# Regrouping the routed batches into three sorted groups, with a deeper accumulator ring

A Trainium2 kernel in raw Bass, reviewed for correctness before it was run.

## The reference

~~~python
import numpy as np
import jax
import jax.numpy as jnp
def _softmax(x, axis=-1):
    return jax.nn.softmax(x, axis=axis)
def _gelu(x):
    return jax.nn.gelu(x, approximate=True)
def _silu(x):
    return jax.nn.silu(x)
def _sigmoid(x):
    return jax.nn.sigmoid(x)
def _layernorm(x, axis=-1, eps=1e-05):
    m = jnp.mean(x, axis=axis, keepdims=True)
    v = jnp.var(x, axis=axis, keepdims=True)
    return (x - m) / jnp.sqrt(v + eps)
def _scatter_add(tgt, idx, src, axis=0):
    return tgt.at[idx].add(src)
def _segment_sum(src, seg, n):
    return jax.ops.segment_sum(src, seg, n)
kernel_name = 'mk_seq_postln_d1_jaxref_r8_7b682f'
def setup_inputs(seed: int=0):
    np.random.seed(seed)
    _w = jnp.asarray
    def _L0_attn_setup():
        import jax, jax.numpy as jnp
        import numpy as np
        D_MODEL = 128
        NUM_HEADS = 16
        D_K = D_MODEL // NUM_HEADS
        ROPE_THETA = 10000.0
        def _apply_rope(t):
            S, dk = (t.shape[-2], t.shape[-1])
            inv_freq = 1.0 / ROPE_THETA ** (jnp.arange(0, dk, 2) / dk)
            angles = jnp.outer(jnp.arange(S), inv_freq)
            cos = jnp.repeat(jnp.cos(angles), 2, axis=-1).astype(t.dtype)
            sin = jnp.repeat(jnp.sin(angles), 2, axis=-1).astype(t.dtype)
            t_even = t[..., 0::2]
            t_odd = t[..., 1::2]
            t_rot = jnp.stack([-t_odd, t_even], axis=-1).reshape(t.shape)
            return t * cos + t_rot * sin
        key = jax.random.key(seed)
        kx, kq, kk, kv, ko = jax.random.split(key, 5)
        B, S = (4, 256)
        std = (2.0 / (D_MODEL + D_MODEL)) ** 0.5
        def w(k):
            return jax.random.truncated_normal(k, -3.0, 3.0, (D_MODEL, D_MODEL), jnp.float32) * std
        return {'x': jax.random.normal(kx, (B, S, D_MODEL), jnp.float32), 'Wq': w(kq), 'Wk': w(kk), 'Wv': w(kv), 'Wo': w(ko)}
    _L0_attn_in = _L0_attn_setup()
    def _L0_ffn_setup():
        import jax, jax.numpy as jnp
        import numpy as np
        D, H, E, K, S = (128, 256, 8, 2, 1)
        B, L = (4, 256)
        key = jax.random.key(seed)
        ks = jax.random.split(key, 9)
        std = 0.02
        return {'x': jax.random.normal(ks[0], (B, L, D), dtype=jnp.float32), 'router_w': jax.random.normal(ks[1], (E, D), dtype=jnp.float32) * std, 'experts_bias': jnp.zeros((E,), dtype=jnp.float32), 'w1': jax.random.normal(ks[2], (E, D, H), dtype=jnp.float32) * std, 'w3': jax.random.normal(ks[3], (E, D, H), dtype=jnp.float32) * std, 'w2': jax.random.normal(ks[4], (E, H, D), dtype=jnp.float32) * std, 'sw1': jax.random.normal(ks[5], (S, D, H), dtype=jnp.float32) * std, 'sw3': jax.random.normal(ks[6], (S, D, H), dtype=jnp.float32) * std, 'sw2': jax.random.normal(ks[7], (S, H, D), dtype=jnp.float32) * std}
    _L0_ffn_in = _L0_ffn_setup()
    _d = {'L0_attn_x': _L0_attn_in['x'], 'L0_attn_Wq': _L0_attn_in['Wq'], 'L0_attn_Wk': _L0_attn_in['Wk'], 'L0_attn_Wv': _L0_attn_in['Wv'], 'L0_attn_Wo': _L0_attn_in['Wo'], 'L0_ffn_router_w': _L0_ffn_in['router_w'], 'L0_ffn_experts_bias': _L0_ffn_in['experts_bias'], 'L0_ffn_w1': _L0_ffn_in['w1'], 'L0_ffn_w3': _L0_ffn_in['w3'], 'L0_ffn_w2': _L0_ffn_in['w2'], 'L0_ffn_sw1': _L0_ffn_in['sw1'], 'L0_ffn_sw3': _L0_ffn_in['sw3'], 'L0_ffn_sw2': _L0_ffn_in['sw2']}
    _x0 = _d['L0_attn_x']
    _d['L0_attn_x'] = jax.random.normal(jax.random.fold_in(jax.random.key(seed), 1), (8, 512, 128), dtype=_x0.dtype)
    del _x0
    return _d
def reference(L0_attn_x, L0_attn_Wq, L0_attn_Wk, L0_attn_Wv, L0_attn_Wo, L0_ffn_router_w, L0_ffn_experts_bias, L0_ffn_w1, L0_ffn_w3, L0_ffn_w2, L0_ffn_sw1, L0_ffn_sw3, L0_ffn_sw2):
    def _L0_attn_ref(x, Wq, Wk, Wv, Wo):
        import jax, jax.numpy as jnp
        import numpy as np
        D_MODEL = 128
        NUM_HEADS = 16
        D_K = D_MODEL // NUM_HEADS
        ROPE_THETA = 10000.0
        def _apply_rope(t):
            S, dk = (t.shape[-2], t.shape[-1])
            inv_freq = 1.0 / ROPE_THETA ** (jnp.arange(0, dk, 2) / dk)
            angles = jnp.outer(jnp.arange(S), inv_freq)
            cos = jnp.repeat(jnp.cos(angles), 2, axis=-1).astype(t.dtype)
            sin = jnp.repeat(jnp.sin(angles), 2, axis=-1).astype(t.dtype)
            t_even = t[..., 0::2]
            t_odd = t[..., 1::2]
            t_rot = jnp.stack([-t_odd, t_even], axis=-1).reshape(t.shape)
            return t * cos + t_rot * sin
        B, S, D = x.shape
        H, dk = (NUM_HEADS, D_K)
        q = jnp.einsum('bsi,io->bso', x, Wq).reshape(B, S, H, dk).swapaxes(1, 2)
        k = jnp.einsum('bsi,io->bso', x, Wk).reshape(B, S, H, dk).swapaxes(1, 2)
        v = jnp.einsum('bsi,io->bso', x, Wv).reshape(B, S, H, dk).swapaxes(1, 2)
        q = _apply_rope(q)
        k = _apply_rope(k)
        scores = jnp.einsum('bhqd,bhkd->bhqk', q, k) / dk ** 0.5
        causal = jnp.tril(jnp.ones((S, S), dtype=bool))
        scores = jnp.where(causal, scores, -jnp.inf)
        attn = jax.nn.softmax(scores, axis=-1)
        out = jnp.einsum('bhqk,bhkd->bhqd', attn, v)
        out = out.swapaxes(1, 2).reshape(B, S, D)
        return jnp.einsum('bsi,io->bso', out, Wo)
    def _L0_ffn_ref(x, router_w, experts_bias, w1, w3, w2, sw1, sw3, sw2):
        import jax, jax.numpy as jnp
        import numpy as np
        D, H, E, K, S = (128, 256, 8, 2, 1)
        B, L = (4, 256)
        b, l, d = x.shape
        xf = x.reshape(-1, d)
        sg = jnp.einsum('td,sdh->tsh', xf, sw1)
        su = jnp.einsum('td,sdh->tsh', xf, sw3)
        shared_out = jnp.einsum('tsh,shd->td', jax.nn.silu(sg) * su, sw2)
        logits = xf @ router_w.T + experts_bias
        rw, sel = jax.lax.top_k(logits, K)
        rw = jax.nn.softmax(rw.astype(jnp.float32), axis=-1).astype(x.dtype)
        cw = (jax.nn.one_hot(sel, E, dtype=x.dtype) * rw[..., None]).sum(axis=1)
        g = jnp.einsum('td,edh->teh', xf, w1)
        u = jnp.einsum('td,edh->teh', xf, w3)
        eo = jax.nn.silu(g) * u
        moe_out = jnp.einsum('te,teh,ehd->td', cw, eo, w2)
        return (moe_out + shared_out).reshape(b, l, d)
    x = L0_attn_x
    x = _layernorm(x + _L0_attn_ref(x, L0_attn_Wq, L0_attn_Wk, L0_attn_Wv, L0_attn_Wo), axis=-1)
    x = _layernorm(x + _L0_ffn_ref(x, L0_ffn_router_w, L0_ffn_experts_bias, L0_ffn_w1, L0_ffn_w3, L0_ffn_w2, L0_ffn_sw1, L0_ffn_sw3, L0_ffn_sw2), axis=-1)
    return x
_drawn_inputs = setup_inputs
def setup_inputs(seed=0):
    import zlib
    import numpy as np
    out = dict(_drawn_inputs(seed))
    spreads = {'L0_ffn_experts_bias': (0.0, 0.8)}
    factors = {'L0_ffn_router_w': 8.0,
     'L0_ffn_w1': 8.0,
     'L0_ffn_w3': 8.0,
     'L0_ffn_w2': 8.0,
     'L0_ffn_sw1': 6.965,
     'L0_ffn_sw3': 6.879,
     'L0_ffn_sw2': 6.885}
    for name, (base, spread) in spreads.items():
        noise = np.random.default_rng([zlib.crc32(name.encode()), seed]).standard_normal(out[name].shape)
        drawn = base * np.exp(spread * noise) if base else spread * noise
        out[name] = jnp.asarray(drawn.astype(out[name].dtype))
    for name, factor in factors.items():
        out[name] = (out[name] * factor).astype(out[name].dtype)
    return out
~~~

## The kernel before

This version passed the check below.

Parts that the change does not touch are left out, as marked.

~~~python
from contextlib import ExitStack
import numpy as np
import concourse.bass as bass
from concourse import mybir
ALU = mybir.AluOpType
ACT = mybir.ActivationFunctionType
F32 = mybir.dt.float32
BF16 = mybir.dt.bfloat16
I32 = mybir.dt.int32
U32 = mybir.dt.uint32
AX_X = mybir.AxisListType.X
P = 128
NEG = -3.0e38
EPS = 1e-5
TWO_ONES = float(np.array([0x3F803F80], np.uint32).view(np.float32)[0])
SLOTS = [(0, 0), (0, 1), (1, 0), (1, 1), (0, 2), (2, 0)]
SORTED = [[0, 1], [2, 3], [4, 5], [6], [7]]
VALUES_AT, V_AT = 2.51, 3.53
PREVIOUS = [(3.03, "heads_T", 0), (4.64, "norm", 0), (5.05, "heads_T", 1), (5.57, "norm", 1), (7.66, "out_T", 0),
            (8.42, "out", 0), (8.0, "ln1_stats", 0), (8.57, "ln1", 0), (9.32, "x1_T", 0),
            (11.45, "router", 0), (12.18, "weights", 0)]
NEXT = [(5.04, "x_T", 0), (6.01, "project", 0), (6.95, "project", 1), (8.45, "rope", 0), (10.6, "rest", 0),
        (11.92, "low", 0)]
MAX_AT = [(24.28, 36.36, 37.18), (7.0, 16.32, 16.98)]
COUNT_AT, RANK_AT, SCATTER_AT, SCATTER_STEP = 12.6, 13.0, 13.6, 0.7
SHARED_AT, SHARED_STEP = 12.0, 2.4
ROUTED_AT, ROUTED_MARGIN = 28.0, 1.0
STEP_APART = 0.9
T_BEFORE, TANH_AFTER, GLU_AFTER, DOWN_AFTER, STORE_AFTER = 1.4, 0.4, 0.8, 1.5, 2.0
GATHER_AFTER, GATHER_STEP, COMBINE_AFTER = 4.0, 0.5, 2.0
def build_block(nc, x, wq, wk, wv, wo, cos, sin, ident, mask, router, bias, experts, consts, out):
    B, S, D = x.shape
    NE = experts.shape[0]
    E = NE - 1
    W = experts.shape[2]
    H = 16
    DK = D // H
    T = S // P
    SCALE = float(DK) ** -0.5
    KS = DK * len(SLOTS)
    KZ = 96
    KM = KZ + 3
    PER_PV = 4
    HH = H // 2
    MAX_UNITS = []
    for half in range(2):
        for i in range(T):
            stride = {0: 128, 1: 256, 2: 512, 3: 512}[i]
            n = S // stride
            MAX_UNITS += [(i, half * HH + h, n, stride) for h in range(0, HH, n)]
    NA = len(MAX_UNITS)
    NAH = NA // 2
    PAIR_UNITS = [[(0, 1, 0), (0, 3, 3 * P)], [(0, 0, 0)], [(1, 1, 0), (1, 3, 3 * P)], [(1, 0, 0)],
                  [(0, 2, 0), (1, 2, 2 * P)]]
    NU = len(PAIR_UNITS)
    NB = NU * (H // 2)
    GROUPS = H // PER_PV
    UPG = NB // GROUPS
    PRING = 2 * UPG
    group_of = {s: g for g, members in enumerate(SORTED) for s in members}
    TILES = [2 * len(members) * S // P + E - 1 for members in SORTED]
    NT = max(TILES)
    MOST = max(len(members) for members in SORTED) * T
    XQ = 4
    XRING, WRING, YRING, HRING, TRING = 3, 4, 4, 3, 3
    X1RING, ACCRING = 4, 5
    events = []
    def add(at, kind, *key):
        events.append((at, len(events), kind, key))
    def period(s):
        return NB * s
    for s in range(B):
        now = period(s)
        for v in range(NB):
            add(now + v, "scores", s, v)
        for g in range(GROUPS):
            add(now + VALUES_AT + UPG * (g + 1), "values", s, g)
        for at, kind, n in PREVIOUS:
            add(now + NB + at, kind, s, n)
        add(now + V_AT, "v", s, 0)
        for at, kind, n in NEXT:
            add(now - NB + at, kind, s, n)
        for half, (begin, end, rows) in enumerate(MAX_AT):
            start = now - NB if half == 0 else now
            for k in range(NAH):
                add(start + begin + (end - begin) * k / (NAH - 1), "max", s, NAH * half + k)
            add(start + rows, "max_rows", s, half)
        add(now - NB + 1.0, "load_x", s)
        add(now + NB + 0.5, "load_residual", s)
        add(now - NB + 12.5, "store_parts", s)
        add(now - NB + 20.5, "stack", s, 0)
        add(now - NB + 37.4, "maxima", s, 0)
        add(now + 0.7 if s > 0 else now - 19.0, "stack", s, 1)
        add(now + 17.2, "maxima", s, 1)
        for t in range(T):
            add(now + NB + SHARED_AT + SHARED_STEP * t, "step", "shared", s, t)
    begins = [period(members[-1] + 1) + ROUTED_AT for members in SORTED]
    begins.append(begins[-1] + TILES[-1])
    gathered_from = []
    for g, members in enumerate(SORTED):
        over = period(members[-1] + 1)
        add(over + COUNT_AT, "count", g)
        add(over + RANK_AT, "rank", g)
        n = 0
        for s in members:
            for t in range(T):
                for r in range(2):
                    add(over + SCATTER_AT + SCATTER_STEP * n, "scatter", g, s, t, r)
                    n += 1
        for q in range((TILES[g] + XQ - 1) // XQ):
            step = (begins[g + 1] - begins[g] - ROUTED_MARGIN) / TILES[g]
            at = begins[g] + step * XQ * (q - 2) if q > 2 else begins[g] - T_BEFORE - 1.0 + 0.01 * q
            add(at + 0.2, "load_rows", g, q)
        for k in range(TILES[g]):
            step = (begins[g + 1] - begins[g] - ROUTED_MARGIN) / TILES[g]
            at = begins[g] + step * k
            add(at, "step", "routed", g, k)
            add(max(at - step * (WRING - 1) + 0.3, over + RANK_AT + 0.5 + 0.01 * k), "weight", g, k)
            last_at = at
        n = 0
        for s in members:
            begin = last_at + GATHER_AFTER + GATHER_STEP * n
            for t in range(T):
                for r in range(2):
                    add(last_at + GATHER_AFTER + GATHER_STEP * n, "gather", g, s, t, r)
                    n += 1
            end = last_at + GATHER_AFTER + GATHER_STEP * n
            add(end + COMBINE_AFTER, "combine", s)
            add(end + COMBINE_AFTER + 1.0, "ln2_stats", s)
            add(end + COMBINE_AFTER + 2.0, "ln2", s)
            add(end + COMBINE_AFTER + 3.0, "out_rows", s)
    steps, last_at = [], None
    for at, _, kind, key in sorted(events):
        if kind == "step":
            last_at = at if last_at is None else max(at, last_at + STEP_APART)
            steps.append((last_at, key))
    for i, (at, key) in enumerate(steps):
        if key[0] == "routed":
            add(at - T_BEFORE, "T", *key[1:])
        add(at, "gate", i)
        add(at + TANH_AFTER, "tanh", i)
        add(at + GLU_AFTER, "glu", i)
        add(at + DOWN_AFTER, "down", i)
        add(at + STORE_AFTER, "shared_rows" if key[0] == "shared" else "store_rows", i)
    STEP = [key for _, key in steps]
    step_of = {key: i for i, key in enumerate(STEP)}
    order = [(kind, key) for _, _, kind, key in sorted(events) if kind != "step"]
    pv_use, m_use, xy_use, weight_use, rows_use, routed_use, shared_use = {}, {}, {}, {}, {}, {}, {}
    for kind, key in order:
        if kind in ("x_T", "v", "values", "max_rows", "out_T", "out", "x1_T"):
            pv_use[(kind, *key)] = len(pv_use)
        if kind == "project":
            for n in range(2):
                m_use[(kind, *key, n)] = len(m_use)
        if kind == "max":
            m_use[(kind, *key)] = len(m_use)
        if kind == "heads_T":
            for n in range(2):
                m_use[(kind, *key, n)] = len(m_use)
        if kind in ("router", "count", "rank", "T", "down"):
            xy_use[(kind, *key)] = len(xy_use)
        if kind == "weight":
            weight_use[key] = len(weight_use)
        if kind == "load_rows":
            rows_use[key] = len(rows_use)
        if kind == "T":
            routed_use[key] = len(routed_use)
    for i, key in enumerate(STEP):
        if key[0] == "shared":
            shared_use[i] = len(shared_use)
    weight_step = [step_of[("routed", *key)] for key in weight_use]
    rows_key = list(rows_use)
    routed_key = list(routed_use)
    with ExitStack() as ctx:
        def sb(name, shape, dt=F32):
            return ctx.enter_context(nc.sbuf_tensor(name, shape, dt))
        def sem(name):
            return ctx.enter_context(nc.semaphore(name))
        wq_sb = sb("wq_sb", [P, D]); wk_sb = sb("wk_sb", [P, D]); wv_sb = sb("wv_sb", [P, D])
        wo_sb = sb("wo_sb", [P, D])
        wqr_sb = sb("wqr_sb", [P, D]); wkr_sb = sb("wkr_sb", [P, D])
        cos_sb = sb("cos_sb", [P, S]); sin_sb = sb("sin_sb", [P, S])
        ident_sb = sb("ident_sb", [P, P]); mask_f = sb("mask_f", [P, P])
        ident_bf = sb("ident_bf", [P, P], BF16); mask_bf = sb("mask_bf", [P, P], BF16)
        bias_sb = sb("bias_sb", [P, E]); router_sb = sb("router_sb", [P, E])
        consts_sb = sb("consts_sb", [P, consts.shape[1]])
        minus_half = sb("minus_half", [P, T]); zeros = sb("zeros", [P, D])
        x_t = sb("x_t", [P, T, D]); x_r = sb("x_r", [P, T, D]); xT = sb("xT", [P, S])
        qk = sb("qk", [P, 2, S]); rest = sb("rest", [P, 2, S])
        parts = sb("parts", [P, 3, 2, S], BF16)
        stack = sb("stack", [KM, 2, H, S], BF16)
        va = sb("va", [P, T, H, 32])
        negmax = sb("negmax", [P, H, T]); mrest = sb("mrest", [HH * T, P])
        mparts = sb("mparts", [HH * T, 3, P], BF16)
        probs = sb("probs", [P, PRING, S])
        ot = sb("ot", [P, GROUPS, S]); rden = sb("rden", [P, T, H]); on = sb("on", [P, T, D])
        onT = sb("onT", [P, S])
        r1 = sb("r1", [P, T, D]); stats = sb("stats", [P, T, 6]); mv = sb("mv", [P, T, 2])
        veps = sb("veps", [P, T]); rstd = sb("rstd", [P, T])
        x1 = sb("x1", [P, X1RING, T, D]); x1T = sb("x1T", [P, 2, S])
        logits = sb("logits", [P, T, E]); top = sb("top", [P, T, 8]); topi = sb("topi", [P, T, 8], U32)
        topf = sb("topf", [P, T, 2]); gap = sb("gap", [P, T]); egap = sb("egap", [P, T])
        den2 = sb("den2", [P, T]); rw = sb("rw", [P, B, T, 2])
        hot = sb("hot", [P, 2, B, T, E]); both = sb("both", [P, B, T, E])
        above = sb("above", [E, MOST]); tiles_of = sb("tiles_of", [E, 1]); padded = sb("padded", [E, P])
        place = sb("place", [P, 2, MOST, E]); slot_f = sb("slot_f", [P, 2, MOST]); slot = sb("slot", [P, 2, B, T], U32)
        reached = sb("reached", [1, NT, E]); expert_f = sb("expert_f", [1, NT]); expert = sb("expert", [1, 2, NT], I32)
        w_shared = sb("w_shared", [P, W]); w_tile = sb("w_tile", [P, WRING, W])
        xg = sb("xg", [P, XRING, XQ, D]); xgT = sb("xgT", [P, TRING, P])
        th = sb("th", [P, 2, 2 * P]); gate = sb("gate", [P, 2, 2 * P]); hid = sb("hid", [P, HRING, 2 * P])
        y_routed = sb("y_routed", [P, YRING, D]); y_shared = sb("y_shared", [P, 2, D])
        yg = sb("yg", [P, 2, T, 2, D])
        acc = sb("acc", [P, ACCRING, T, D])
        stats2 = sb("stats2", [P, T, 6]); mv2 = sb("mv2", [P, T, 2])
        veps2 = sb("veps2", [P, T]); rstd2 = sb("rstd2", [P, T])
        y_sb = sb("y_sb", [P, T, D])
        scratch = nc.dram_tensor("parts_scratch", [3, 2, P, S], BF16).ap()
        rows_in = [nc.dram_tensor(f"rows_in{n}", [NT * P, D], F32).ap() for n in range(2)]
        rows_out = [nc.dram_tensor(f"rows_out{n}", [NT * P, D], F32).ap() for n in range(2)]
        ps = ctx.enter_context(nc.psum_tensor("ps", [P, 8, S], F32))
        SC, M, PV, GU, XY = 0, 2, 4, 5, 7
        at = 0
        column = {}
        for name, wide in (("earlier", P), ("ones", P), ("iota", E), ("thr", MOST), ("below", E), ("upto", E), ("tile", NT * E)):
            column[name] = consts_sb[:, at:at + wide]
            at += wide
        ident_in = sem("ident_in"); qk_in = sem("qk_in"); first_in = sem("first_in"); bias_in = sem("bias_in")
        shared_in = sem("shared_in"); zeroed = sem("zeroed"); x_in = sem("x_in"); xr_in = sem("xr_in")
        setup_v = sem("setup_v"); setup_p = sem("setup_p"); zeros_set = sem("zeros_set"); stack_p = sem("stack_p")
        pv_full = sem("pv_full"); pv_free = sem("pv_free"); m_full = sem("m_full"); m_free = sem("m_free")
        xy_full = sem("xy_full"); xy_free = sem("xy_free")
        part0 = sem("part0"); part1 = sem("part1"); part2 = sem("part2"); rest_done = sem("rest_done"); qk_sb = sem("qk_sb")
        scr_out = sem("scr_out"); stacked = [sem("stacked_first_half"), sem("stacked_second_half")]
        max_in = sem("max_in"); max_chain = sem("max_chain")
        st_ps = sem("st_ps"); exp_done = sem("exp_done"); masked = sem("masked")
        rden_done = sem("rden_done"); ln1_chain = sem("ln1_chain"); var1 = sem("var1"); rstd1_done = sem("rstd1_done")
        x1_sb = sem("x1_sb"); route_chain = sem("route_chain"); gap_done = sem("gap_done"); egap_done = sem("egap_done")
        hot_done = sem("hot_done"); rw_done = sem("rw_done")
        count_chain = sem("count_chain"); pad_done = sem("pad_done"); slot_chain = sem("slot_chain")
        slot_done = sem("slot_done"); expert_done = sem("expert_done")
        scattered = [sem("scattered_even"), sem("scattered_odd")]
        rows_here = [sem(f"rows_here{n}") for n in range(XRING)]
        w_here = [sem(f"w_here{n}") for n in range(WRING)]
        gu_full = sem("gu_full"); th_done = sem("th_done"); gate_done = sem("gate_done"); hid_done = sem("hid_done")
        rows_stored = [sem(f"rows_stored{n}") for n in range(YRING)]
        acc_done = sem("acc_done"); gathered = [sem("gathered_even"), sem("gathered_odd")]
        add_chain = sem("add_chain"); combined = sem("combined")
        ln2_chain = sem("ln2_chain"); var2 = sem("var2"); rstd2_done = sem("rstd2_done")
        y_sb_done = sem("y_sb_done"); out_done = sem("out_done")
        block = ctx.enter_context(nc.Block())
        STACK = 16 * 2 * len(SLOTS)
        FIRST_LOADS = 6
        def scatters_before(g):
            return sum(2 * T * len(SORTED[n]) for n in range(g % 2, g + 1, 2))
        def stores_of(n, g):
            return sum(1 for i, key in enumerate(routed_key) if i % YRING == n and key[0] <= g)
        @block.sync
        def _(sp):
            def load_x(s):
                if s > 0:
                    sp.wait_ge(pv_full, pv_use[("x_T", s - 1, 0)] + 1)
                sp.dma_start(x_t[:, :, :], x[s].rearrange("(t p) d -> p t d", p=P)).then_inc(x_in, 16)
            def load_residual(s):
                if s > 0:
                    sp.wait_ge(pv_free, pv_use[("out", s - 1, 0)] + 1)
                sp.dma_start(x_r[:, :, :], x[s].rearrange("(t p) d -> p t d", p=P)).then_inc(xr_in, 16)
# ... lines 267 to 309 left out
            def store_rows(i):
# ... lines 311 to 313 left out
                if k == 0 and g >= 2:
                    for s in SORTED[g - 2]:
                        sp.wait_ge(gathered[s % 2], 16 * 2 * T * (s // 2 + 1))
                sp.dma_start(rows_out[g % 2][k * P:(k + 1) * P, :], y_routed[:, use % YRING, :])\
# ... lines 318 to 359 left out
        def _(pool):
# ... lines 361 to 392 left out
            def scatter(g, s, t, r):
                if s == SORTED[g][0] and t == 0 and r == 0:
                    pool.wait_ge(slot_done, g + 1)
                    if g < 2:
# ... lines 397 to 401 left out
                pool.indirect_dma_start(
                    out=rows_in[g % 2], out_offset=bass.IndirectOffsetOnAxis(ap=slot[:, r, s, t:t + 1], axis=0),
                    in_=x1[:, s % X1RING, t, :], in_offset=None).then_inc(scattered[g % 2], 16)
            def gather(g, s, t, r):
                if s == SORTED[g][0] and t == 0 and r == 0:
                    for n in range(YRING):
                        pool.wait_ge(rows_stored[n], 16 * stores_of(n, g))
# ... lines 409 to 413 left out
            def add_shared(i):
                _, s, t = STEP[i]
                pool.wait_ge(xy_free, xy_use[("down", i)] + 1)
                if t == 0 and s >= ACCRING:
                    pool.wait_ge(y_sb_done, T * (s - ACCRING + 1))
                pool.tensor_tensor(acc[:, s % ACCRING, t, :], x1[:, s % X1RING, t, :], y_shared[:, shared_use[i] % 2, :],
                                   ALU.add).then_inc(acc_done, 1)
            for kind, key in order:
# ... lines 422 to 535 left out
        def _(pe):
# ... lines 537 to 632 left out
            def x1_transposes(s):
                pv_bank_free(("x1_T", s, 0))
                for t in range(T):
                    pe.wait_ge(x1_sb, s * T + t + 1)
                    last = pe.transpose(ps[:, PV, t * P:(t + 1) * P], x1[:, s % X1RING, t, :], ident_sb[:, :])
                last.then_inc(pv_full, 1)
            def route(s):
# ... lines 640 to 645 left out
            def count_experts(g):
                members = SORTED[g]
                pe.wait_ge(hot_done, members[-1] + 1)
                xy_bank_free(("count", g))
# ... lines 650 to 654 left out
            def rank(g):
                members = SORTED[g]
                n = len(members) * T
                s0 = members[0]
# ... lines 659 to 750 left out
        def _(dve):
# ... lines 752 to 810 left out
            def layernorm1_end(s):
                if s >= X1RING:
                    g = group_of[s - X1RING]
                    dve.wait_ge(scattered[g % 2], 16 * scatters_before(g))
                    dve.wait_ge(acc_done, T * (s - X1RING + 1))
                layernorm_end(s, r1, mv, rstd, rstd1_done, x1[:, s % X1RING, :, :], x1_sb)
            ROUTE = 6
            def route(s):
# ... lines 819 to 847 left out
            def pad_counts(g):
                n = len(SORTED[g]) * T
                use = xy_use[("count", g)]
                dve.wait_ge(xy_full, use + 1)
# ... lines 852 to 856 left out
            def place_rows(g):
                members = SORTED[g]
                n = len(members) * T
                s0, s1 = members[0], members[-1] + 1
# ... lines 861 to 888 left out
            def combine(s):
                dve.wait_ge(gathered[s % 2], 16 * 2 * T * (s // 2 + 1))
                dve.wait_ge(acc_done, T * (s + 1))
                dve.wait_ge(rw_done, s + 1)
                total = acc[:, s % ACCRING, :, :]
                for r in range(2):
                    for t in range(T):
# ... lines 896 to 898 left out
            def layernorm2_stats(s):
                layernorm_stats(s, acc[:, s % ACCRING, :, :], stats2, mv2, veps2, ln2_chain, var2)
            def layernorm2_end(s):
                if s > 0:
                    dve.wait_ge(out_done, s * 16)
                layernorm_end(s, acc[:, s % ACCRING, :, :], mv2, rstd2, rstd2_done, y_sb, y_sb_done)
            dve.memset(stack[32:64, :, :, :], 0.0).then_inc(setup_v, 1)
            dve.wait_ge(qk_in, 32)
# ... lines 907 to 946 left out
_INS = ["x", "wq", "wk", "wv", "wo", "cos", "sin", "ident", "mask", "router", "bias", "experts", "consts"]
def kernel(L0_attn_x, L0_attn_Wq, L0_attn_Wk, L0_attn_Wv, L0_attn_Wo, L0_ffn_router_w, L0_ffn_experts_bias,
# ... lines 949 to 952 left out
    B, S, D = L0_attn_x.shape
    H, E = 16, L0_ffn_w1.shape[0]
# ... lines 955 to 960 left out
    experts = np.concatenate([one(np.asarray(L0_ffn_w1), np.asarray(L0_ffn_w3), np.asarray(L0_ffn_w2)),
                              one(np.asarray(L0_ffn_sw1), np.asarray(L0_ffn_sw3), np.asarray(L0_ffn_sw2))], axis=0)
    most = max(len(members) for members in SORTED) * S // P
    tiles = max(2 * len(members) * S // P + E - 1 for members in SORTED)
    wide = lambda row: np.tile(np.asarray(row, np.float32), (P, 1))
    square = lambda f: np.pad(f(np.ones((E, E), np.float32)), ((0, P - E), (0, 0)))
# ... lines 967 to 979 left out
    args = [nc.dram_tensor(f"in_{k}", arrays[f"in_{k}"].shape, mybir.dt.from_np(arrays[f"in_{k}"].dtype),
                           kind="ExternalInput").ap() for k in _INS]
    out = nc.dram_tensor("out", (B, S, D), F32, kind="ExternalOutput").ap()
# ... lines 983 to 986 left out
~~~

## The change

The eight sequences are sorted by expert in groups of three, three and two instead of 2, 2, 2, 1, 1. Fewer groups mean fewer padded expert tiles and fewer routed steps in all: 85 instead of 99. Results of a group of three come back later, so the accumulator ring grows from five to six. The shared expert can then keep writing new sequences while the first group is still in its routed steps.

~~~diff
--- before.py
+++ after.py
@@ -13,9 +13,9 @@
 NEG = -3.0e38
 EPS = 1e-5
 TWO_ONES = float(np.array([0x3F803F80], np.uint32).view(np.float32)[0])
 SLOTS = [(0, 0), (0, 1), (1, 0), (1, 1), (0, 2), (2, 0)]
-SORTED = [[0, 1], [2, 3], [4, 5], [6], [7]]
+SORTED = [[0, 1, 2], [3, 4, 5], [6, 7]]
 VALUES_AT, V_AT = 2.51, 3.53
 PREVIOUS = [(3.03, "heads_T", 0), (4.64, "norm", 0), (5.05, "heads_T", 1), (5.57, "norm", 1), (7.66, "out_T", 0),
             (8.42, "out", 0), (8.0, "ln1_stats", 0), (8.57, "ln1", 0), (9.32, "x1_T", 0),
             (11.45, "router", 0), (12.18, "weights", 0)]
@@ -62,9 +62,9 @@
     NT = max(TILES)
     MOST = max(len(members) for members in SORTED) * T
     XQ = 4
     XRING, WRING, YRING, HRING, TRING = 3, 4, 4, 3, 3
-    X1RING, ACCRING = 4, 5
+    X1RING, ACCRING = 4, 6
     events = []
     def add(at, kind, *key):
         events.append((at, len(events), kind, key))
     def period(s):
~~~

## The check

The check is the build for the chip, then a run in the instruction-level simulator with its race detector on. The run must end, and the outputs must be finite and agree with the reference within bounds. The ways it can end:

A. it passes
B. a data race: two accesses to the same memory (SBUF, PSUM or DRAM) that nothing orders, a PSUM bank conflict among them
C. a semaphore race: a wait that different increments can meet, or an increment or clear that is not ordered with a wait and can change what the wait sees
D. deadlock or hang: instructions wait on each other for ever, whether the build finds the cycle, the simulator stops, or the run times out
E. NaN or inf turns up in an output or on the way
F. wrong values: finite, but they differ from the reference by more than the check allows
G. a read of memory that was never written or still holds another tile's data, or an access out of bounds
H. the build refuses the kernel: no space, an operand or instruction that the hardware rules do not allow, or a check of the builder such as low-precision accumulation
I. the chip stops the program with an error

## The review, before the run

**Sizes.** `TILES` becomes 31, 31, 23, so `NT` = 31 and `MOST` = 12. An expert can receive at most 1536 tokens, which is 12 tiles, and `most` in `kernel()` follows `SORTED`. Summing the `sb(...)` tensors gives about 205 KB per partition, of which the extra `acc` slot is 2 KB. The Trainium skill's SBUF page gives about 208 KiB usable, so it fits. A rank output of 12 × 8 = 96 columns fits a PSUM bank.

**x1 ring (4 slots).** `layernorm1_end(s)` waits on `scatters_before(g)` for the group of s-4, and on `acc_done`. Sequences 4 to 6 wait for 16·24 on the even semaphore, and sequence 7 waits for 16·24 on the odd one. No group needs a slot that its own later member must free. Safe.

**acc ring.** `NB` = 40. The shared step of sequence 5 sits at 252 and `combine(0)` near 273, so a ring of 5 would have blocked. With 6, sequence 6 writes slot 0 at 292, behind `y_sb_done`. Safe.

**gathered / yg.** Sequences 0 and 2 now share `gathered[0]` and a `yg` slot inside one group. The wait for 128 in `combine(0)` is unambiguous only if gather(2) first waits for `combined`. That line is not shown, but two slots indexed by parity need it per sequence. In the order, combine(0) is at last_at+10 and gather(2) at last_at+12, so such a wait causes no cycle.

**rows_out reuse.** `store_rows` waits for every member of `SORTED[g - 2]`. Safe.

**Event order.** Each engine issues its work in the order of the `at` values, so the waits cannot close a cycle if each one's producer comes earlier in that order; a wait whose producer comes later has to be checked. The scatter times are `over + SCATTER_AT + SCATTER_STEP * n`.
- Before, with 16 scatters, the last came at over + 13.6 + 0.7·15 = over + 24.1. The first `load_rows` came at over + 28 − 1.4 − 1.0 + 0.2 = over + 25.8, so every scatter preceded the loads.
- Now there are 24 scatters, and the last comes at over + 13.6 + 0.7·23 = over + 29.7. The load stays at over + 25.8, and the transpose `T` of the first routed tile at over + 26.6.

For group 0, over = 120:
- `load_rows(0,0)` at 145.8 must wait for all 24 scatters, since any row can belong to the first tile.
- PE reaches `T(0,0)` at 146.6 and waits for those rows. Scores of units 27, 28 and 29 (147, 148, 149) sit behind it in PE's queue.
- Scatter n=20 is at 147.6, n=21 at 148.3 and n=23 at 149.7, all on the Pool queue.

This closes a cycle if Pool has per-unit attention work between scatters. The `masked` semaphore sits after `exp_done`, so some engine masks the probabilities in SBUF after exp. DVE already carries 44 row-max reductions per sequence, and spacing scatters 0.7 apart suggests that Pool interleaves them with that masking. The mask body is not shown.

With masking on Pool, the mask of unit 27 comes before scatter 20. It waits for exp, then for scores 27 on PE, then for `T(0,0)`, then for `load_rows`, then for scatters 20 to 23. Those are behind the mask on Pool. A lag of one or two units in the mask does not break the cycle. Group 1 has the same offsets; group 2, with 16 scatters, does not.

If masking were on DVE, Pool would have only scatters in that window and the stall would resolve.

**Numerics.** Padding rows hold zeros or older finite rows and are not gathered. The arithmetic is unchanged.

**Least trust:** the unchanged `SCATTER_AT`, `SCATTER_STEP` and `ROUTED_AT` against 24 scatters per group.

Chances: A 0.14, B 0.03, C 0.04, D 0.74, E 0.01, F 0.01, G 0.01, H 0.02, I 0.00.

Forecast: D

## The result

The version deadlocked.

~~~text
DeadlockException: Deadlock detected!
simulate(): machine quiescent with 11 timeline(s) still parked — deadlock:
  core 0 I-10876: parked on SemWait { wait: SyncWait { sync_type: semaphore, id: 114, ant_name: Some("m_full"), wait_mode: sem_ge_imm, wait_value: Some(214), wait_reg: None }, receive_overhead_ns: 7 }
  core 0 I-10878: parked on DeviceAcquire { device: Engine { engine: DVE, component: WAIT_STAGE }, role: OTHER, parts: DeviceParts { mask: 65535, mode: 0 } }
  core 0 I-10880: parked on DeviceAcquire { device: Engine { engine: DVE, component: WAIT_STAGE }, role: OTHER, parts: DeviceParts { mask: 65535, mode: 0 } }
  core 0 I-10882: parked on DeviceAcquire { device: Engine { engine: DVE, component: WAIT_STAGE }, role: OTHER, parts: DeviceParts { mask: 65535, mode: 0 } }
  core 0 I-10884: parked on DeviceAcquire { device: Engine { engine: DVE, component: WAIT_STAGE }, role: OTHER, parts: DeviceParts { mask: 65535, mode: 0 } }
  core 0 I-2361: parked on SemWait { wait: SyncWait { sync_type: semaphore, id: 129, ant_name: Some("exp_done"), wait_mode: sem_ge_imm, wait_value: Some(148), wait_reg: None }, receive_overhead_ns: 35 }
  core 0 I-2363: parked on DeviceAcquire { device: Engine { engine: Pool, component: WAIT_STAGE }, role: OTHER, parts: DeviceParts { mask: 65535, mode: 0 } }
  core 0 I-306: parked on SemWait { wait: SyncWait { sync_type: semaphore, id: 146, ant_name: Some("scattered_even"), wait_mode: sem_ge_imm, wait_value: Some(384), wait_reg: None }, receive_overhead_ns: 0 }
  core 0 I-3737: parked on SemWait { wait: SyncWait { sync_type: semaphore, id: 116, ant_name: Some("xy_full"), wait_mode: sem_ge_imm, wait_value: Some(18), wait_reg: None }, receive_overhead_ns: 8 }
  core 0 I-3739: parked on DeviceAcquire { device: Engine { engine: Activation, component: WAIT_STAGE }, role: OTHER, parts: DeviceParts { mask: 65535, mode: 0 } }
  core 0 I-6961: parked on SemWait { wait: SyncWait { sync_type: semaphore, id: 148, ant_name: Some("rows_here0"), wait_mode: sem_ge_imm, wait_value: Some(16), wait_reg: None }, receive_overhead_ns: 12 }
  Core 0: PE waits for SP, SP waits for PL, PL waits for ACT, ACT waits for PE.
  Core 0: PE is stuck at I-6961 (EventSemaphore, just before kernel.py:676): rows_here0 (Sem148) is 0 and must be >= 16. SP I-306 (DMACopy, kernel.py:298) would add 16, but SP is stuck at it; 7 more instructions would add to it.
[cut]
~~~

## The repair

A later version passed the same check. Against the failing version:

~~~diff
--- before.py
+++ after.py
@@ -8,19 +8,19 @@
 BF16 = mybir.dt.bfloat16
 I32 = mybir.dt.int32
 U32 = mybir.dt.uint32
 AX_X = mybir.AxisListType.X
 P = 128
 NEG = -3.0e38
 EPS = 1e-5
 TWO_ONES = float(np.array([0x3F803F80], np.uint32).view(np.float32)[0])
 SLOTS = [(0, 0), (0, 1), (1, 0), (1, 1), (0, 2), (2, 0)]
-SORTED = [[0, 1, 2], [3, 4, 5], [6, 7]]
+SORTED = [[0, 1], [2, 3], [4, 5], [6, 7]]
 VALUES_AT, V_AT = 2.51, 3.53
 PREVIOUS = [(3.03, "heads_T", 0), (4.64, "norm", 0), (5.05, "heads_T", 1), (5.57, "norm", 1), (7.66, "out_T", 0),
             (8.42, "out", 0), (8.0, "ln1_stats", 0), (8.57, "ln1", 0), (9.32, "x1_T", 0),
             (11.45, "router", 0), (12.18, "weights", 0)]
 NEXT = [(5.04, "x_T", 0), (6.01, "project", 0), (6.95, "project", 1), (8.45, "rope", 0), (10.6, "rest", 0),
         (11.92, "low", 0)]
 MAX_AT = [(24.28, 36.36, 37.18), (7.0, 16.32, 16.98)]
 COUNT_AT, RANK_AT, SCATTER_AT, SCATTER_STEP = 12.6, 13.0, 13.6, 0.7
 SHARED_AT, SHARED_STEP = 12.0, 2.4
@@ -57,19 +57,19 @@
     GROUPS = H // PER_PV
     UPG = NB // GROUPS
     PRING = 2 * UPG
     group_of = {s: g for g, members in enumerate(SORTED) for s in members}
     TILES = [2 * len(members) * S // P + E - 1 for members in SORTED]
     NT = max(TILES)
     MOST = max(len(members) for members in SORTED) * T
     XQ = 4
     XRING, WRING, YRING, HRING, TRING = 3, 4, 4, 3, 3
-    X1RING, ACCRING = 4, 6
+    X1RING, ACCRING = 4, 5
     events = []
     def add(at, kind, *key):
         events.append((at, len(events), kind, key))
     def period(s):
         return NB * s
     for s in range(B):
         now = period(s)
         for v in range(NB):
             add(now + v, "scores", s, v)
~~~

## Which parts matter

Each of these was run through the same check:

- only the part of the repair at lines 17 to 17 (from `SORTED = [[0, 1, 2], [3, 4, 5], [6, 7]]`) of the failing version: passed the check
- only the part of the repair at lines 66 to 66 (from `X1RING, ACCRING = 4, 6`) of the failing version: deadlocked, as before

## Why

The fault is `SORTED = [[0, 1, 2], [3, 4, 5], [6, 7]]` together with event times that were left as they were. Each engine issues its instructions in the order of the sorted event times. The first row load of a group needs all the group's scatters, so all scatters should precede it in that order.

A group of two has 2·2·4 = 16 scatters, the last at over + 13.6 + 0.7·15 = over + 24.1. The first `load_rows` is at over + 28 − 1.4 − 1.0 + 0.2 = over + 25.8. A group of three has 24 scatters, the last at over + 29.7, which is after the load.

For group 0, over = 120. The events in code order are:

- 145.8, SP: `load_rows(0,0)`, which waits for `scattered_even` 16·24 = 384.
- 146.6, PE: `T(0,0)`, which waits for those rows. ACT has its own wait for the result of this transpose.
- 147, `scores` of unit 27 of sequence 3.
- 147.6 to 149.7, Pool: scatters 20 to 23.

The message fits these places.

- PE waits for `rows_here0` >= 16, and the load that would add it is stuck on SP at `scattered_even` >= 384.
- Of the groups on the even semaphore, group 0 has `scatters_before(0)` = 24 and group 2 has 40, and 24·16 = 384, so the stuck load belongs to group 0.
- There are 8 + 8 + 6 = 22 loads over three slots. Slot 0 gets eight of them, which are the stuck one and the "7 more instructions".
- ACT is parked on `xy_full` >= 18. Before `T(0,0)` come 3 routers, 12 shared downs, one count and one rank, which are 17 uses. So the 18th is `T(0,0)` itself, which PE has not run.
- Pool is parked on `exp_done` >= 148. If `exp_done` rises once per score unit (the line is left out), then 3·40 + 28 = 148 is unit 27 of sequence 3. ACT's exp of that unit lies behind its wait for `T(0,0)`.

So the load on SP needs scatters that stand later on Pool. Pool stands at an earlier wait for ACT, ACT stands at its wait for `T(0,0)`, and PE stands at `T(0,0)` for the load. DVE is parked on `m_full`. The reported cycle runs through PE, SP, Pool and ACT and does not need DVE.

The `SORTED` line of the repair removes the cycle. With `[[0, 1], [2, 3], [4, 5], [6, 7]]` no group has more than 16 scatters, and the last one again precedes the first load. That line alone passed. It cures the cycle and does not hide it, since the code of the waits is unchanged, with counts that follow the group size, and the waits can now be met.

The `X1RING, ACCRING` line plays no part. Changed alone it deadlocked as before, and with `SORTED` repaired the kernel passed with a ring of six as well as five.

A repair that keeps groups of three would move the times, for example `SCATTER_STEP` = 0.5, which puts the last scatter at over + 25.1. This is not run.

The evidence does not settle whether groups of three would meet a later obstacle once this cycle is gone. It also does not settle what Pool does after its `exp_done` wait, because that code is left out. The review's mask is an inference from the `masked` semaphore.

## On a chip

The chip would hang too, and the run would end in a timeout. The Trainium skill's overview page says that the engines run their own instruction streams and synchronize only through semaphores, and the waits in the code form a closed ring that no timing can open. No run on a chip is shown.

## The review in hindsight

The forecast was right. The deciding step was to put numbers on the event times: "Now there are 24 scatters, and the last comes at over + 13.6 + 0.7·23 = over + 29.7. The load stays at over + 25.8". It then asked what on Pool could stand between the scatters, and named unit 27, which fits the tool's `exp_done` >= 148.

One link differs from the report. The review wrote that the mask "waits for exp, then for scores 27 on PE, then for `T(0,0)`". ACT was in fact parked on `xy_full` >= 18, its own wait for the result of `T(0,0)`, ahead of that exp. The `xy_use` counting was visible: 3 routers, 12 shared downs, one count and one rank precede `T(0,0)`, so it is use 17 and its waiter needs 18. This link closes the cycle even if the scores of unit 27 had already been issued.

The review marked Pool's exp-dependent work as unseen and made its conclusion conditional on it. That was fair, since the body is left out.

## What to carry to other kernels

When a kernel orders its instructions by fixed times, a change in the size of a group can move the last producer while the first consumer stays put. Recompute the last producer's time and the first consumer's time for the largest group, and require the first to be smaller. If it is not, look for work on the producer's engine between the two that waits, through any chain of engines, on something behind the consumer. A deeper ring does not help with a cycle that holds no wait on that ring: here the kernel deadlocked with an accumulator ring of six and of five.
